# A change to a kernel

A Trainium2 kernel in Tile for eight cores. Each change is traced through the code before it is run; then its result is given, and at the end why.

## The inputs

From the reference program:

~~~python
kernel_name = 'mk_adaln_d1_jaxref_r8_e971c3'
~~~

The reference program's inputs, by name, type and shape, before any split over the cores:

~~~text
L0_attn_x: bfloat16 [1, 2048, 256]
L0_attn_w_qa: bfloat16 [256, 96]
L0_attn_q_a_norm_w: bfloat16 [96]
L0_attn_w_qb: bfloat16 [96, 3072]
L0_attn_w_kva: bfloat16 [256, 128]
L0_attn_kv_a_norm_w: bfloat16 [64]
L0_attn_w_kvb: bfloat16 [64, 4096]
L0_attn_w_o: bfloat16 [2048, 256]
L0_ffn_w_gate: bfloat16 [256, 8]
L0_ffn_wi_0: bfloat16 [8, 256, 128]
L0_ffn_wi_1: bfloat16 [8, 256, 128]
L0_ffn_wo: bfloat16 [8, 128, 256]
L0_c: bfloat16 [1, 256]
L0_wmod: bfloat16 [256, 1536]
~~~

## The kernel

This version passes the check below.

~~~python
import numpy as np
import ml_dtypes
import concourse.bass as bass
from concourse import mybir
BF = mybir.dt.bfloat16
F32 = mybir.dt.float32
ALU = mybir.AluOpType
ACTF = mybir.ActivationFunctionType
GROUPS = [list(range(8))]
S, D, H, NB = 2048, 256, 16, 16
QL, KL, DN, DR = 96, 64, 128, 64
SCALE = 1.0 / np.sqrt(192.0)
def input_shard_spec():
    ax = ("core_a", "core_b", "hbm")
    return {
        "L0_attn_w_qb": (None, ax),
        "L0_attn_w_kvb": (None, ax),
        "L0_attn_w_o": (ax, None),
    }
def _tables():
    inv = (1.0 / (10000.0 ** (np.arange(0, DR, 2, dtype=np.float32) / DR))).astype(np.float32)
    fr = np.outer(np.arange(S, dtype=np.float32), inv)
    emb = np.concatenate((fr, fr), -1)
    cos, sin = np.cos(emb), np.sin(emb)
    tok = np.concatenate((cos, sin), -1).reshape(2, 8, 8, 16, 128)
    tok = tok.transpose(2, 1, 3, 0, 4).reshape(8, 128, 2, 128)
    tra = np.stack((cos.T, sin.T), 1)
    con = np.zeros((128, 10, 128), np.float32)
    con[:, 0] = np.eye(128)
    con[:, 1] = np.triu(np.ones((128, 128)))
    for e in range(8):
        con[e, 2 + e, :] = 1.0
    b = ml_dtypes.bfloat16
    return tok.astype(b), tra.astype(b), con.astype(b)
def kernel(tc, ins, outs):
    nc = tc.nc
    out = outs[0][0]
    x = ins["L0_attn_x"][0]
    tok_np, tra_np, con_np = _tables()
    tok_d = nc.inline_tensor(tok_np, name="tok_tab")
    tra_d = nc.inline_tensor(tra_np, name="tra_tab")
    con_d = nc.inline_tensor(con_np, name="con_tab")
    with tc.sbuf_pool(name="w", bufs=1) as wp, tc.sbuf_pool(name="a", bufs=2) as ap_, \
            tc.psum_pool(name="ps", bufs=1) as pp:
        def wt(shape, dt=BF, name=None):
            return wp.tile(shape, dt, name=name)
        def mm_ps(shape, dt=F32):
            return pp.tile(shape, dt, name="mm", tag="mm", bufs=2)
        pid = nc.sync.partition_id()
        xv = x.rearrange("(b r p) d -> r b p d", r=8, p=16)
        idt = wt([128, 2, 128], name="idt")
        esel = wt([128, 8, 128], name="esel")
        xt = [wt([128, D], name=f"xt{j}") for j in range(2)]
        xo = [None, wt([64, D], name="xo2"), wt([64, D], name="xo3")]
        cs = wt([128, 2, 128], name="cs")
        cT = wt([128, 2], name="cT")
        wmA = wt([128, 2, 512], name="wmA")
        wmB = wt([128, 2, 1024], name="wmB")
        wcat = wt([128, 2, 288], name="wcat")
        wqb = wt([QL, 384], name="wqb")
        wkvb = wt([KL, 512], name="wkvb")
        wo_a = wt([128, 2, 256], name="wo_a")
        wqn_b = wt([QL, 1], name="wqn_b")
        wkn_b = wt([KL, 1], name="wkn_b")
        wqn = wt([QL, 1], F32, name="wqn")
        wkn = wt([128, 1], F32, name="wkn")
        tra = [wt([128, 2, 1024], name=f"tra{j}") for j in range(2)]
        wg = wt([128, 2, 8], name="wg")
        wi0 = [wt([128, 8, 128], name=f"wi0{k}") for k in range(2)]
        wi1 = [wt([128, 8, 128], name=f"wi1{k}") for k in range(2)]
        wo = wt([128, 8, 256], name="wo")
        wm = ins["L0_wmod"][:, :].rearrange("(k p) n -> p k n", p=128)
        nc.scalar.dma_start(out=cT[:], in_=ins["L0_c"][0].rearrange("(k p) -> p k", p=128))
        nc.scalar.dma_start(out=wmA[:], in_=wm[:, :, 0:512])
        nc.sync.dma_start(out=xt[0][:], in_=xv[bass.ds(pid, 1), 0:8])
        nc.sync.dma_start(out=idt[:], in_=con_d[:, 0:2, :])
        nc.sync.dma_start(out=wcat[:, :, 96:224], in_=ins["L0_attn_w_kva"][:, :].rearrange("(k p) n -> p k n", p=128))
        nc.sync.dma_start(out=wcat[:, :, 0:96], in_=ins["L0_attn_w_qa"][:, :].rearrange("(k p) n -> p k n", p=128))
        nc.sync.dma_start(out=cs[:], in_=tok_d[bass.ds(pid, 1)].rearrange("o p j d -> (o p) j d"))
        nc.sync.dma_start(out=xt[1][:], in_=xv[bass.ds(pid, 1), 8:16])
        nc.gpsimd.dma_start(out=wqn_b[:], in_=ins["L0_attn_q_a_norm_w"][:].rearrange("(p o) -> p o", o=1))
        nc.gpsimd.dma_start(out=wkn_b[:], in_=ins["L0_attn_kv_a_norm_w"][:].rearrange("(p o) -> p o", o=1))
        nc.sync.dma_start(out=wqb[:], in_=ins["L0_attn_w_qb"][:, :])
        nc.sync.dma_start(out=wkvb[:], in_=ins["L0_attn_w_kvb"][:, :])
        nc.sync.dma_start(out=tra[0][64:128], in_=tra_d[:, :, 0:1024])
        def after(dma, dep):
            tc.add_manual_dep(dma.ins, dep.ins.name,
                              mybir.DependencyInfo(mybir.DependencyClass.Sync, mybir.DependencyReason.DATA),
                              reason="bulk load after the gather's operands")
        def bulk1(dep):
            after(nc.sync.dma_start(out=wo_a[:], in_=ins["L0_attn_w_o"][:, :].rearrange("(h p) n -> p h n", p=128)), dep)
            after(nc.sync.dma_start(out=wmB[:], in_=wm[:, :, 512:1536]), dep)
        def bulk2(dep):
            after(nc.sync.dma_start(out=tra[1][64:128], in_=tra_d[:, :, 1024:2048]), dep)
            after(nc.sync.dma_start(out=wg[:], in_=ins["L0_ffn_w_gate"][:, :].rearrange("(k p) n -> p k n", p=128)), dep)
            after(nc.sync.dma_start(out=esel[:], in_=con_d[:, 2:10, :]), dep)
            for i in range(1, 3):
                after(nc.sync.dma_start(out=xo[i][:], in_=xv[bass.ds(pid, 1), 4 * i + 4:4 * i + 8]), dep)
            for k in range(2):
                after(nc.sync.dma_start(out=wi0[k][:], in_=ins["L0_ffn_wi_0"][:, 128 * k:128 * k + 128, :].rearrange("e p m -> p e m")), dep)
                after(nc.sync.dma_start(out=wi1[k][:], in_=ins["L0_ffn_wi_1"][:, 128 * k:128 * k + 128, :].rearrange("e p m -> p e m")), dep)
            after(nc.sync.dma_start(out=wo[:], in_=ins["L0_ffn_wo"][:, :, :].rearrange("e p n -> p e n")), dep)
        ident = idt[:, 0]
        tri = idt[:, 1]
        nhalf = wt([128, 4], F32, name="nhalf")
        nc.gpsimd.memset(nhalf[:], -0.5)
        th = wt([128, 2], F32, name="th")
        nc.scalar.activation(out=th[:], in_=cT[:], func=ACTF.Tanh, scale=0.5)
        sc2 = wt([128, 2], F32, name="sc2")
        nc.vector.scalar_tensor_tensor(out=sc2[:], in0=th[:], scalar=1.0, in1=cT[:], op0=ALU.add, op1=ALU.mult)
        sc = wt([128, 2], name="sc")
        nc.vector.tensor_scalar(out=sc[:], in0=sc2[:], scalar1=0.5, scalar2=None, op0=ALU.mult)
        mod = wt([128, 8], F32, name="mod")
        def modcols(wm_, col0, dst):
            ps = mm_ps([128, 4])
            for m in range(4):
                for k in range(2):
                    nc.tensor.matmul(ps[:, m:m + 1], wm_[:, k, col0 + 128 * m:col0 + 128 * m + 128], sc[:, k:k + 1],
                                     start=(k == 0), stop=(k == 1))
            nc.vector.tensor_copy(out=mod[:, dst:dst + 2], in_=ps[:, 0:2])
            nc.vector.tensor_scalar(out=mod[:, dst + 2:dst + 4], in0=ps[:, 2:4], scalar1=1.0, scalar2=None, op0=ALU.add)
        modcols(wmA, 0, 0)
        def rot_cols(dst, src, n):
            d = dst.rearrange("p k (i two) -> p k i two", two=2)
            s = src.rearrange("p k (i two) -> p k i two", two=2)
            nc.gpsimd.tensor_scalar(out=d[:, :, :, 0], in0=s[:, :, :, 1], scalar1=-1.0, scalar2=0.0, op0=ALU.mult, op1=ALU.add)
            nc.gpsimd.tensor_copy(out=d[:, :, :, 1], in_=s[:, :, :, 0])
        rot_cols(wcat[:, :, 224:288], wcat[:, :, 160:224], 64)
        def ln_stats(src, n, tag):
            st = ap_.tile([n, 6], F32, name="st" + tag)
            nc.vector.bn_stats(out=st[:], in_=src)
            mv = ap_.tile([n, 2], F32, name="mv" + tag)
            nc.vector.bn_aggr(out=mv[:], in_=st[:])
            ve = ap_.tile([n, 1], F32, name="ve" + tag)
            nc.vector.tensor_scalar(out=ve[:], in0=mv[:, 1:2], scalar1=1e-5, scalar2=None, op0=ALU.add)
            rs = ap_.tile([n, 1], F32, name="rs" + tag)
            nc.gpsimd.tensor_tensor(out=rs[:], in0=ve[:], in1=nhalf[0:n, 0:1], op=ALU.pow)
            return mv, rs
        def ln_apply(src, stats, mi, n, ps, tag):
            mv, rs = stats
            xn = ap_.tile([n, 256], BF, name="xn" + tag)
            nc.vector.tensor_scalar(out=xn[:], in0=src, scalar1=mv[:, 0:1], scalar2=rs[:], op0=ALU.subtract, op1=ALU.mult)
            hT = ap_.tile([128, 2, n], BF, name="hT" + tag)
            for k in range(2):
                nc.tensor.transpose(ps[:, k], xn[:, 128 * k:128 * k + 128], ident[0:n, 0:n])
            nc.vector.tensor_scalar(out=hT[:, 0], in0=ps[:, 0], scalar1=mod[:, mi + 2:mi + 3],
                                    scalar2=mod[:, mi:mi + 1], op0=ALU.mult, op1=ALU.add)
            nc.scalar.activation(out=hT[:, 1], in_=ps[:, 1], func=ACTF.Identity, scale=mod[:, mi + 3:mi + 4],
                                 bias=mod[:, mi + 1:mi + 2])
            return hT
        kq = [wt([128, 8, 256], name=f"kq{j}") for j in range(2)]
        va = [wt([128, 8, 72], name=f"va{j}") for j in range(2)]
        wvo_all = wt([128, 8, 256], name="wvo_all")
        nc.vector.memset(wkn[:], 1.0)
        nc.vector.tensor_copy(out=wkn[0:64], in_=wkn_b[:])
        nc.vector.tensor_copy(out=wqn[:], in_=wqn_b[:])
        mine = [wt([128, 256], name=f"mine{j}") for j in range(2)]
        kt = [wt([128, 128], name=f"kt{j}") for j in range(2)]
        kT = [wt([128, 4, 8, 16], name=f"kT{i}") for i in range(4)]
        wq = wt([96, 2, 128], name="wq")
        wr = wt([96, 2, 128], name="wr")
        def big(shape, dt=F32):
            return pp.tile(shape, dt, name="s", tag="s", bufs=2)
        def p1_a(j):
            return ln_stats(xt[j][:], 128, "p")
        def p1_b(j, stats):
            return ln_apply(xt[j][:], stats, 0, 128, mm_ps([128, 2, 128], BF), "p")
        def p1_c(j, hT):
            y = big([128, 288])
            for k in range(2):
                nc.tensor.matmul(y[:], hT[:, k], wcat[:, k], start=(k == 0), stop=(k == 1))
            ss = ap_.tile([128, 2], F32, name="ss")
            junk = ap_.tile([128, 96], F32, name="junk")
            nc.scalar.activation(out=junk[:], in_=y[:, 0:96], func=ACTF.Square, scale=float(96 ** -0.5), accum_out=ss[:, 0:1])
            nc.scalar.activation(out=junk[:, 0:64], in_=y[:, 96:160], func=ACTF.Square, scale=0.125, accum_out=ss[:, 1:2])
            kr = ap_.tile([128, 128], F32, name="kr")
            nc.vector.tensor_tensor(out=kr[:], in0=y[:, 160:288], in1=cs[:, j], op=ALU.mult)
            nc.vector.tensor_tensor(out=kt[j][:, 64:128], in0=kr[:, 0:64], in1=kr[:, 64:128], op=ALU.add)
            nc.vector.tensor_scalar(out=ss[:], in0=ss[:], scalar1=1e-6, scalar2=None, op0=ALU.add)
            rr = ap_.tile([128, 2], F32, name="rr")
            nc.gpsimd.tensor_tensor(out=rr[:], in0=ss[:], in1=nhalf[:, 0:2], op=ALU.pow)
            return y, rr
        def p1_d(j, y, rr):
            qn = ap_.tile([128, 96], BF, name="qn")
            nc.vector.tensor_scalar(out=kt[j][:, 0:64], in0=y[:, 96:160], scalar1=rr[:, 1:2], scalar2=None, op0=ALU.mult)
            nc.vector.tensor_scalar(out=qn[:], in0=y[:, 0:96], scalar1=rr[:, 0:1], scalar2=None, op0=ALU.mult)
            return qn
        def p1_e(j, qn):
            ps = big([128, 2, 128], BF)
            nc.tensor.transpose(ps[:, 0], kt[j][:], ident)
            nc.tensor.transpose(ps[0:96, 1], qn[:], ident)
            nc.vector.tensor_scalar(out=mine[j][:, 0:128], in0=ps[:, 0], scalar1=wkn[:], scalar2=None, op0=ALU.mult)
            return nc.scalar.activation(out=mine[j][0:96, 128:256], in_=ps[0:96, 1], func=ACTF.Copy, scale=wqn[:])
        def gather(j):
            with tc.collective(replica_groups=GROUPS, shared_outs=[kq[j][:], va[j][:]], sems=2) as cc:
                s0, s1 = cc.sems
                i0 = cc.remote_dma_broadcast_einops(kq[j][:], mine[j][:], remote_sem=s0, repeat="R p f -> S p R f")
                i1 = cc.remote_dma_broadcast_einops(va[j][:, :, 0:64], kt[j][:, 0:64], remote_sem=s1,
                                                    repeat="R (b p) l -> S (R p) b l", sizes=dict(p=16))
                cc.wait_inc(s0, i0, acquire=[kq[j][:]])
                cc.wait_inc(s1, i1, acquire=[va[j][:]])
        def kview(i):
            j, c = divmod(i, 2)
            return kq[j][:, :, 0:128].rearrange("q r (b p) -> q b r p", p=16)[:, 4 * c:4 * c + 4]
        def absorb_T():
            ps = mm_ps([128, 4, 128], BF)
            for h in range(2):
                nc.tensor.transpose(ps[:, h, 0:96], wqb[:, 192 * h:192 * h + 128], idt[0:96, 0, 0:96])
                nc.tensor.transpose(ps[:, 2 + h, 0:64], wkvb[:, 256 * h:256 * h + 128], idt[0:64, 0, 0:64])
                nc.tensor.transpose(ps[:, 2 + h, 64:128], wkvb[:, 256 * h + 128:256 * h + 256], idt[0:64, 0, 0:64])
            wT = wt([128, 4, 128], name="wT")
            nc.scalar.copy(out=wT[:, 0:2, 0:96], in_=ps[:, 0:2, 0:96])
            nc.scalar.copy(out=wT[:, 2:4], in_=ps[:, 2:4])
            return wT
        def absorb_mm():
            ps = mm_ps([128, 2, 64])
            for h in range(2):
                nc.tensor.matmul(ps[0:96, h], wT[:, h, 0:96], wT[:, 2 + h, 0:64], start=True, stop=True)
            nc.scalar.copy(out=wq[:, :, 0:64], in_=ps[0:96])
        wog = wt([128, 8, 256], name="wog")
        ga = wt([128, 256], F32, name="ga")
        gb = wt([128, 256], F32, name="gb")
        def late_weights():
            scb = wt([128, 2, 128], name="scb")
            for k in range(2):
                nc.vector.tensor_copy(out=scb[:, k], in_=sc[:, k:k + 1].broadcast_to([128, 128]))
            modcols(wmB, 256, 4)
            yield
            for col0, g, nm in ((0, ga, "ga"), (768, gb, "gb")):
                ps = mm_ps([128, 256])
                for k in range(2):
                    nc.tensor.matmul(ps[:], scb[:, k], wmB[:, k, col0:col0 + 256], start=(k == 0), stop=(k == 1))
                mg = wt([128, 256], F32, name=nm + "m")
                sg = wt([128, 256], F32, name=nm + "s")
                nc.vector.tensor_scalar(out=sg[:], in0=ps[:], scalar1=0.0, scalar2=2.0, op0=ALU.is_ge, op1=ALU.mult)
                nc.vector.tensor_scalar(out=sg[:], in0=sg[:], scalar1=-1.0, scalar2=None, op0=ALU.add)
                nc.vector.tensor_tensor(out=mg[:], in0=ps[:], in1=sg[:], op=ALU.mult)
                nc.vector.scalar_tensor_tensor(out=g[:], in0=mg[:], scalar=0.25, in1=sg[:], op0=ALU.max, op1=ALU.mult)
                yield
            ps = mm_ps([128, 256])
            for h in range(2):
                nc.tensor.matmul(ps[64 * h:64 * h + 64], wT[:, 2 + h, 64:128], wo_a[:, h], start=True, stop=True)
            wkn2 = wt([128, 1], F32, name="wkn2")
            wvo = wt([128, 256], name="wvo")
            nc.vector.tensor_copy(out=wkn2[0:64], in_=wkn_b[:])
            nc.vector.tensor_copy(out=wkn2[64:128], in_=wkn_b[:])
            nc.vector.scalar_tensor_tensor(out=wvo[:], in0=ps[:], scalar=wkn2[:], in1=ga[:], op0=ALU.mult, op1=ALU.mult)
            with tc.collective(replica_groups=GROUPS, shared_outs=[wvo_all[:]], sems=1) as cc:
                inc = cc.remote_dma_broadcast_einops(wvo_all[:], wvo[:], remote_sem=cc.sems[0], repeat="R p f -> S p R f")
                cc.wait_inc(cc.sems[0], inc, acquire=[wvo_all[:]])
            yield
            yield
            for e in range(8):
                nc.gpsimd.tensor_tensor(out=wog[:, e], in0=wo[:, e], in1=gb[:], op=ALU.mult)
        o_in = [wt([128, 8, 128], name="oin0"), wt([64, 8, 128], name="oin2"), wt([64, 8, 128], name="oin3")]
        qts = {}
        def qproj(i):
            j, c = divmod(i, 2)
            qa = kq[j][0:96, :, 128:256].rearrange("q r (b p) -> q b r p", p=16)[:, 4 * c:4 * c + 4]
            qt = ap_.tile([128, 2, 512], BF, name="qt")
            qts[i] = qt
            for h in range(2):
                p1 = mm_ps([128, 512])
                nc.tensor.matmul(p1[:], wq[:, h], qa, start=True, stop=True)
                p2 = mm_ps([128, 512])
                nc.tensor.matmul(p2[:], wr[:, h], qa, start=True, stop=True)
                nc.vector.tensor_tensor(out=qt[:, h], in0=p1[:], in1=tra[j][:, 0, 512 * c:512 * c + 512], op=ALU.mult)
                t2 = ap_.tile([128, 512], BF, name="t2")
                nc.vector.tensor_tensor(out=t2[64:128], in0=p2[64:128], in1=tra[j][64:128, 1, 512 * c:512 * c + 512], op=ALU.mult)
                nc.vector.tensor_tensor(out=qt[64:128, h], in0=qt[64:128, h], in1=t2[64:128], op=ALU.add)
                yield
        def attn(i):
            nkb = 4 * i + 4
            qt = qts[i]
            o = [pp.tile([128, 4, 65], F32, name=f"o{h}") for h in range(2)]
            ps_ = {}
            def av(kb):
                j, b = divmod(kb, 8)
                p = ps_.pop(kb)
                for h in range(2):
                    for sb in range(max(0, kb - 4 * i), 4):
                        nc.tensor.matmul(o[h][:, sb], p[:, h, 128 * sb:128 * sb + 128], va[j][:, b, 0:65],
                                         start=(kb == 0 and sb == 0), stop=(kb == 4 * i + sb), skip_group_check=True)
            for kb in range(nkb):
                q0 = 128 * max(0, kb - 4 * i)
                s = big([128, 2, 512])
                kTb = kT[kb // 4][:, kb % 4].rearrange("q r p -> q (r p)")
                for h in range(2):
                    nc.tensor.matmul(s[:, h, q0:512], kTb, qt[:, h, q0:512], start=True, stop=True)
                p = ap_.tile([128, 2, 512], BF, name="p", bufs=5)
                ps_[kb] = p
                nc.scalar.activation(out=p[:, :, q0:512], in_=s[:, :, q0:512], func=ACTF.Exp, scale=float(SCALE))
                if kb >= 4 * i:
                    for h in range(2):
                        nc.vector.tensor_tensor(out=p[:, h, q0:q0 + 128], in0=p[:, h, q0:q0 + 128], in1=tri, op=ALU.mult)
                yield
                if kb >= 2:
                    av(kb - 2)
            av(nkb - 2)
            av(nkb - 1)
            on = ap_.tile([128, 4, 128], BF, name="on")
            for h in range(2):
                rc = ap_.tile([128, 4, 1], F32, name="rc")
                nc.vector.reciprocal(out=rc[:], in_=o[h][:, :, 64:65])
                nc.vector.tensor_tensor(out=on[:, :, 64 * h:64 * h + 64], in0=o[h][:, :, 0:64],
                                        in1=rc[:].broadcast_to([128, 4, 64]), op=ALU.mult)
            dst = (o_in[0][0:64], o_in[0][64:128], o_in[1][:], o_in[2][:])[i]
            with tc.collective(replica_groups=GROUPS, shared_outs=[dst], sems=1) as cc:
                inc = cc.remote_dma_broadcast_einops(dst, on[:], remote_sem=cc.sems[0],
                                                     rearrange="R (S p) b l -> S (b p) R l", sizes=dict(p=16))
                cc.wait_inc(cc.sems[0], inc, acquire=[dst])
        def owner(w):
            n = (128, 64, 64)[w]
            nb = n // 16
            xs = xt[0] if w == 0 else xo[w]
            tag = f"o{w}"
            def psb(shape, dt=F32):
                return mm_ps(shape, dt) if w < 2 else big(shape, dt)
            oT = ap_.tile([128, 8, n], BF, name="oT" + tag, bufs=1)
            for g in range(2):
                ps = psb([128, 4, n], BF)
                for r in range(4):
                    nc.tensor.transpose(ps[:, r], o_in[w][:, 4 * g + r], ident[0:n, 0:n])
                if g == 0 or w < 2:
                    nc.vector.tensor_copy(out=oT[:, 4 * g:4 * g + 4], in_=ps[:])
                else:
                    nc.scalar.copy(out=oT[:, 4 * g:4 * g + 4], in_=ps[:])
            yield
            ps = psb([n, 256])
            for r in range(8):
                nc.tensor.matmul(ps[:], oT[:, r], wvo_all[:, r], start=(r == 0), stop=(r == 7))
            x1 = ap_.tile([n, 256], F32, name="x1" + tag, bufs=1)
            nc.vector.tensor_tensor(out=x1[:], in0=ps[:], in1=xs[:], op=ALU.add)
            stats = ln_stats(x1[:], n, tag)
            yield
            yield
            hT = ln_apply(x1[:], stats, 4, n, psb([128, 2, n], BF), tag)
            yield
            yield
            lg = psb([n, 8])
            for k in range(2):
                nc.tensor.matmul(lg[:], hT[:, k], wg[:, k], start=(k == 0), stop=(k == 1))
            ls = ap_.tile([n, 8], F32, name="ls" + tag)
            nc.vector.tensor_copy(out=ls[:], in_=lg[:])
            m8 = ap_.tile([n, 8], F32, name="m8" + tag)
            nc.vector.max(out=m8[:], in_=ls[:])
            ex = ap_.tile([n, 8], F32, name="ex" + tag)
            nc.vector.tensor_scalar(out=ex[:], in0=ls[:], scalar1=m8[:, 0:1], scalar2=None, op0=ALU.subtract)
            ee = ap_.tile([n, 8], F32, name="ee" + tag)
            nc.scalar.activation(out=ee[:], in_=ex[:], func=ACTF.Exp)
            aa, gT = [], None
            for g in range(2):
                h0 = psb([128, 4, n])
                h1 = psb([128, 4, n])
                for hh, ww in ((h0, wi0), (h1, wi1)):
                    for e in range(4):
                        for k in range(2):
                            nc.tensor.matmul(hh[:, e], ww[k][:, 4 * g + e], hT[:, k], start=(k == 0), stop=(k == 1))
                tt = ap_.tile([128, 4, n], BF, name="tt" + tag)
                nc.scalar.activation(out=tt[:], in_=h0[:], func=ACTF.Tanh, scale=0.5)
                aa_ = ap_.tile([128, 4, n], BF, name="aa" + tag)
                nc.vector.scalar_tensor_tensor(out=aa_[:], in0=tt[:], scalar=1.0, in1=h0[:], op0=ALU.add, op1=ALU.mult)
                bb_ = ap_.tile([128, 4, n], BF, name="bb" + tag)
                nc.vector.tensor_tensor(out=bb_[:], in0=aa_[:], in1=h1[:], op=ALU.mult)
                aa.append(bb_)
                if g == 0:
                    gg = ap_.tile([n, 8], F32, name="gg" + tag)
                    gs = ap_.tile([n, 1], F32, name="gs" + tag)
                    nc.vector.scalar_tensor_tensor(out=gg[:], in0=ls[:], scalar=m8[:, 1:2], in1=ee[:], op0=ALU.is_ge, op1=ALU.mult, accum_out=gs[:])
                    nc.vector.reciprocal(out=gs[:], in_=gs[:])
                    gn = ap_.tile([n, 8], BF, name="gn" + tag)
                    nc.vector.tensor_scalar(out=gn[:], in0=gg[:], scalar1=gs[:], scalar2=0.5, op0=ALU.mult, op1=ALU.mult)
                yield
                if n == 128:
                    yield
            gT = ap_.tile([8, n], BF, name="gT" + tag)
            ps = psb([8, n], BF)
            nc.tensor.transpose(ps[:], gn[:], ident[0:n, 0:n])
            nc.vector.tensor_copy(out=gT[:], in_=ps[:])
            yield
            it = ap_.tile([128, 8, n], BF, name="it" + tag, bufs=1)
            for g in range(2):
                G = psb([128, 4, n])
                for e in range(4):
                    nc.tensor.matmul(G[:, e], esel[0:8, 4 * g + e], gT[:], start=True, stop=True)
                nc.vector.tensor_tensor(out=it[:, 4 * g:4 * g + 4], in0=aa[g][:], in1=G[:], op=ALU.mult)
            yield
            ps = psb([n, 256])
            for e in range(8):
                nc.tensor.matmul(ps[:], it[:, e], wog[:, e], start=(e == 0), stop=(e == 7))
            ym = ap_.tile([n, 256], BF, name="ym" + tag, bufs=1)
            nc.vector.tensor_tensor(out=ym[:], in0=ps[:], in1=x1[:], op=ALU.add)
            ya = ap_.tile([128, nb, 256], BF, name="ya" + tag, bufs=1)
            with tc.collective(replica_groups=GROUPS, shared_outs=[ya[:]], sems=1) as cc:
                inc = cc.remote_dma_broadcast_einops(ya[:], ym[:], remote_sem=cc.sems[0],
                                                     repeat="R (b p) f -> S (R p) b f", sizes=dict(p=16))
                cc.wait_inc(cc.sems[0], inc, acquire=[ya[:]])
            r0 = (0, 1024, 1536)[w]
            nc.sync.dma_start(out=out[r0:r0 + 128 * nb].rearrange("(b q) d -> q b d", q=128), in_=ya[:])
        side = []
        def step():
            while side:
                try:
                    next(side[0])
                    return
                except StopIteration:
                    side.pop(0)
        def drive(main, start=0):
            for t, _ in enumerate(main):
                if t >= start:
                    step()
        def drain(g):
            for _ in g:
                pass
        ET = mybir.EngineType
        with tc.manual_schedule(engines={ET.PE, ET.Activation, ET.DVE, ET.Pool}):
            st0 = p1_a(0)
            for j in range(2):
                nc.gpsimd.memset(mine[j][96:128, 128:256], 0.0)
                nc.gpsimd.memset(va[j][:, :, 64:65], 1.0)
            nc.gpsimd.memset(tra[0][0:64, 0], 1.0)
            h0_ = p1_b(0, st0)
            st1 = p1_a(1)
            y0, rr0 = p1_c(0, h0_)
            nc.gpsimd.memset(wr[:], 0.0)
            h1_ = p1_b(1, st1)
            qn0 = p1_d(0, y0, rr0)
            p1_e(0, qn0)
            wT = absorb_T()
            y1, rr1 = p1_c(1, h1_)
            wqbr = wqb[:].rearrange("p (h n) -> p h n", h=2)[:, :, 128:192]
            gather(0)
            nc.gpsimd.tensor_copy(out=wq[:, :, 64:128], in_=wqbr)
            rot_cols(wr[:, :, 64:128], wqbr, 64)
            nc.gpsimd.memset(tra[1][0:64, 0], 1.0)
            absorb_mm()
            qn1 = p1_d(1, y1, rr1)
            e1 = p1_e(1, qn1)
            bulk1(e1)
            gather(1)
            nc.scalar.copy(out=kT[0][:], in_=kview(0))
            drain(qproj(0))
            nc.vector.tensor_copy(out=kT[1][:], in_=kview(1))
            bulk2(e1)
            q1 = qproj(1)
            side.append(q1)
            drive(attn(0))
            drain(q1)
            def kcopies():
                for i in (2, 3):
                    nc.vector.tensor_copy(out=kT[i][:], in_=kview(i))
                    yield
            q2, q3 = qproj(2), qproj(3)
            side.extend((q2, kcopies(), late_weights()))
            drive(attn(1), 1)
            drain(q2)
            side.append(q3)
            own0 = owner(0)
            side.append(own0)
            drive(attn(2))
            drain(q3)
            drive(attn(3))
            drain(own0)
            drain(owner(1))
            drain(owner(2))
~~~

## The check

Each version is built for the chip and then run in the instruction-level simulator with its race detector on. The run must end, and the outputs must be finite and agree with the reference within bounds. A version can fail by a data race, a semaphore race, a deadlock, NaN or inf, wrong values, a read of memory that it has not written, or a refusal by the build. The simulator fills memory that was never written with NaN and refuses most reads of bytes that still belong to an earlier tile. Tile gives a tile its slot at its first write; tiles of one tag take their slots in the order in which the code first writes them, while other ready work may be reordered; a deadlock over slots is found when the kernel is built.

## Change 1, to the kernel above

~~~diff
--- before.py
+++ after.py
@@ -24,7 +24,8 @@
     cos, sin = np.cos(emb), np.sin(emb)
     tok = np.concatenate((cos, sin), -1).reshape(2, 8, 8, 16, 128)
     tok = tok.transpose(2, 1, 3, 0, 4).reshape(8, 128, 2, 128)
-    tra = np.stack((cos.T, sin.T), 1)
+    tra = np.stack((cos.T, sin.T), 1).reshape(DR, 2, 4, 512).transpose(2, 0, 1, 3)
+    tra = np.concatenate((tra, tra), 1)
     con = np.zeros((128, 10, 128), np.float32)
     con[:, 0] = np.eye(128)
     con[:, 1] = np.triu(np.ones((128, 128)))
@@ -64,7 +65,7 @@
         wkn_b = wt([KL, 1], name="wkn_b")
         wqn = wt([QL, 1], F32, name="wqn")
         wkn = wt([128, 1], F32, name="wkn")
-        tra = [wt([128, 2, 1024], name=f"tra{j}") for j in range(2)]
+        tra = [wt([128, 2, 512], name=f"tra{j}") for j in range(4)]
         wg = wt([128, 2, 8], name="wg")
         wi0 = [wt([128, 8, 128], name=f"wi0{k}") for k in range(2)]
         wi1 = [wt([128, 8, 128], name=f"wi1{k}") for k in range(2)]
@@ -82,27 +83,34 @@
         nc.gpsimd.dma_start(out=wkn_b[:], in_=ins["L0_attn_kv_a_norm_w"][:].rearrange("(p o) -> p o", o=1))
         nc.sync.dma_start(out=wqb[:], in_=ins["L0_attn_w_qb"][:, :])
         nc.sync.dma_start(out=wkvb[:], in_=ins["L0_attn_w_kvb"][:, :])
-        nc.sync.dma_start(out=tra[0][64:128], in_=tra_d[:, :, 0:1024])
+        nc.sync.dma_start(out=tra[0][:], in_=tra_d[0])
         def after(dma, dep):
             tc.add_manual_dep(dma.ins, dep.ins.name,
                               mybir.DependencyInfo(mybir.DependencyClass.Sync, mybir.DependencyReason.DATA),
                               reason="bulk load after the gather's operands")
-        def bulk1(dep):
-            after(nc.sync.dma_start(out=wo_a[:], in_=ins["L0_attn_w_o"][:, :].rearrange("(h p) n -> p h n", p=128)), dep)
-            after(nc.sync.dma_start(out=wmB[:], in_=wm[:, :, 512:1536]), dep)
-        def bulk2(dep):
-            after(nc.sync.dma_start(out=tra[1][64:128], in_=tra_d[:, :, 1024:2048]), dep)
-            after(nc.sync.dma_start(out=wg[:], in_=ins["L0_ffn_w_gate"][:, :].rearrange("(k p) n -> p k n", p=128)), dep)
-            after(nc.sync.dma_start(out=esel[:], in_=con_d[:, 2:10, :]), dep)
-            for i in range(1, 3):
-                after(nc.sync.dma_start(out=xo[i][:], in_=xv[bass.ds(pid, 1), 4 * i + 4:4 * i + 8]), dep)
-            for k in range(2):
-                after(nc.sync.dma_start(out=wi0[k][:], in_=ins["L0_ffn_wi_0"][:, 128 * k:128 * k + 128, :].rearrange("e p m -> p e m")), dep)
-                after(nc.sync.dma_start(out=wi1[k][:], in_=ins["L0_ffn_wi_1"][:, 128 * k:128 * k + 128, :].rearrange("e p m -> p e m")), dep)
-            after(nc.sync.dma_start(out=wo[:], in_=ins["L0_ffn_wo"][:, :, :].rearrange("e p n -> p e n")), dep)
+        bulk = [
+            (wmB[:], wm[:, :, 512:1536]),
+            (wo_a[:], ins["L0_attn_w_o"][:, :].rearrange("(h p) n -> p h n", p=128)),
+            (tra[1][:], tra_d[1]),
+            (tra[2][:], tra_d[2]),
+            (wi0[0][:], ins["L0_ffn_wi_0"][:, 0:128, :].rearrange("e p m -> p e m")),
+            (wi0[1][:], ins["L0_ffn_wi_0"][:, 128:256, :].rearrange("e p m -> p e m")),
+            (wi1[0][:], ins["L0_ffn_wi_1"][:, 0:128, :].rearrange("e p m -> p e m")),
+            (wi1[1][:], ins["L0_ffn_wi_1"][:, 128:256, :].rearrange("e p m -> p e m")),
+            (wo[:], ins["L0_ffn_wo"][:, :, :].rearrange("e p n -> p e n")),
+            (wg[:], ins["L0_ffn_w_gate"][:, :].rearrange("(k p) n -> p k n", p=128)),
+            (esel[:], con_d[:, 2:10, :]),
+            (tra[3][:], tra_d[3]),
+            (xo[1][:], xv[bass.ds(pid, 1), 8:12]),
+            (xo[2][:], xv[bass.ds(pid, 1), 12:16]),
+        ]
+        def load_after(dep):
+            if bulk:
+                dst, src = bulk.pop(0)
+                after(nc.sync.dma_start(out=dst, in_=src), dep)
         ident = idt[:, 0]
         tri = idt[:, 1]
-        nhalf = wt([128, 4], F32, name="nhalf")
+        nhalf = wt([128, 2], F32, name="nhalf")
         nc.gpsimd.memset(nhalf[:], -0.5)
         th = wt([128, 2], F32, name="th")
         nc.scalar.activation(out=th[:], in_=cT[:], func=ACTF.Tanh, scale=0.5)
@@ -131,10 +139,9 @@
             nc.vector.bn_stats(out=st[:], in_=src)
             mv = ap_.tile([n, 2], F32, name="mv" + tag)
             nc.vector.bn_aggr(out=mv[:], in_=st[:])
-            ve = ap_.tile([n, 1], F32, name="ve" + tag)
-            nc.vector.tensor_scalar(out=ve[:], in0=mv[:, 1:2], scalar1=1e-5, scalar2=None, op0=ALU.add)
             rs = ap_.tile([n, 1], F32, name="rs" + tag)
-            nc.gpsimd.tensor_tensor(out=rs[:], in0=ve[:], in1=nhalf[0:n, 0:1], op=ALU.pow)
+            nc.gpsimd.tensor_scalar(out=rs[:], in0=mv[:, 1:2], scalar1=1e-5, scalar2=None, op0=ALU.add)
+            nc.gpsimd.tensor_tensor(out=rs[:], in0=rs[:], in1=nhalf[0:n, 0:1], op=ALU.pow)
             return mv, rs
         def ln_apply(src, stats, mi, n, ps, tag):
             mv, rs = stats
@@ -154,11 +161,14 @@
         nc.vector.memset(wkn[:], 1.0)
         nc.vector.tensor_copy(out=wkn[0:64], in_=wkn_b[:])
         nc.vector.tensor_copy(out=wqn[:], in_=wqn_b[:])
+        ya = [wt([128, n, 256], name=f"ya{n}{k}") for k, n in enumerate((8, 4, 4))]
+        o_in = [wt([128, 8, 128], name="oin0"), wt([64, 8, 128], name="oin2"), wt([64, 8, 128], name="oin3")]
         mine = [wt([128, 256], name=f"mine{j}") for j in range(2)]
         kt = [wt([128, 128], name=f"kt{j}") for j in range(2)]
         kT = [wt([128, 4, 8, 16], name=f"kT{i}") for i in range(4)]
-        wq = wt([96, 2, 128], name="wq")
-        wr = wt([96, 2, 128], name="wr")
+        wn = wt([96, 128], name="wn")
+        wc = wt([96, 2, 64], name="wc")
+        wr = wt([96, 2, 64], name="wr")
         def big(shape, dt=F32):
             return pp.tile(shape, dt, name="s", tag="s", bufs=2)
         def p1_a(j):
@@ -176,9 +186,9 @@
             kr = ap_.tile([128, 128], F32, name="kr")
             nc.vector.tensor_tensor(out=kr[:], in0=y[:, 160:288], in1=cs[:, j], op=ALU.mult)
             nc.vector.tensor_tensor(out=kt[j][:, 64:128], in0=kr[:, 0:64], in1=kr[:, 64:128], op=ALU.add)
-            nc.vector.tensor_scalar(out=ss[:], in0=ss[:], scalar1=1e-6, scalar2=None, op0=ALU.add)
             rr = ap_.tile([128, 2], F32, name="rr")
-            nc.gpsimd.tensor_tensor(out=rr[:], in0=ss[:], in1=nhalf[:, 0:2], op=ALU.pow)
+            nc.gpsimd.tensor_scalar(out=rr[:], in0=ss[:], scalar1=1e-6, scalar2=None, op0=ALU.add)
+            nc.gpsimd.tensor_tensor(out=rr[:], in0=rr[:], in1=nhalf[:, 0:2], op=ALU.pow)
             return y, rr
         def p1_d(j, y, rr):
             qn = ap_.tile([128, 96], BF, name="qn")
@@ -191,14 +201,14 @@
             nc.tensor.transpose(ps[0:96, 1], qn[:], ident)
             nc.vector.tensor_scalar(out=mine[j][:, 0:128], in0=ps[:, 0], scalar1=wkn[:], scalar2=None, op0=ALU.mult)
             return nc.scalar.activation(out=mine[j][0:96, 128:256], in_=ps[0:96, 1], func=ACTF.Copy, scale=wqn[:])
+        cc, sems = None, []
+        def send(dst, src, **pat):
+            sem = sems.pop(0)
+            inc = cc.remote_dma_broadcast_einops(dst, src, remote_sem=sem, **pat)
+            cc.wait_inc(sem, inc, acquire=[dst])
         def gather(j):
-            with tc.collective(replica_groups=GROUPS, shared_outs=[kq[j][:], va[j][:]], sems=2) as cc:
-                s0, s1 = cc.sems
-                i0 = cc.remote_dma_broadcast_einops(kq[j][:], mine[j][:], remote_sem=s0, repeat="R p f -> S p R f")
-                i1 = cc.remote_dma_broadcast_einops(va[j][:, :, 0:64], kt[j][:, 0:64], remote_sem=s1,
-                                                    repeat="R (b p) l -> S (R p) b l", sizes=dict(p=16))
-                cc.wait_inc(s0, i0, acquire=[kq[j][:]])
-                cc.wait_inc(s1, i1, acquire=[va[j][:]])
+            send(kq[j][:], mine[j][:], repeat="R p f -> S p R f")
+            send(va[j][:, :, 0:64], kt[j][:, 0:64], repeat="R (b p) l -> S (R p) b l", sizes=dict(p=16))
         def kview(i):
             j, c = divmod(i, 2)
             return kq[j][:, :, 0:128].rearrange("q r (b p) -> q b r p", p=16)[:, 4 * c:4 * c + 4]
@@ -216,7 +226,7 @@
             ps = mm_ps([128, 2, 64])
             for h in range(2):
                 nc.tensor.matmul(ps[0:96, h], wT[:, h, 0:96], wT[:, 2 + h, 0:64], start=True, stop=True)
-            nc.scalar.copy(out=wq[:, :, 0:64], in_=ps[0:96])
+            nc.scalar.copy(out=wn[:], in_=ps[0:96].rearrange("p h n -> p (h n)"))
         wog = wt([128, 8, 256], name="wog")
         ga = wt([128, 256], F32, name="ga")
         gb = wt([128, 256], F32, name="gb")
@@ -245,30 +255,34 @@
             nc.vector.tensor_copy(out=wkn2[0:64], in_=wkn_b[:])
             nc.vector.tensor_copy(out=wkn2[64:128], in_=wkn_b[:])
             nc.vector.scalar_tensor_tensor(out=wvo[:], in0=ps[:], scalar=wkn2[:], in1=ga[:], op0=ALU.mult, op1=ALU.mult)
-            with tc.collective(replica_groups=GROUPS, shared_outs=[wvo_all[:]], sems=1) as cc:
-                inc = cc.remote_dma_broadcast_einops(wvo_all[:], wvo[:], remote_sem=cc.sems[0], repeat="R p f -> S p R f")
-                cc.wait_inc(cc.sems[0], inc, acquire=[wvo_all[:]])
+            send(wvo_all[:], wvo[:], repeat="R p f -> S p R f")
             yield
             yield
             for e in range(8):
                 nc.gpsimd.tensor_tensor(out=wog[:, e], in0=wo[:, e], in1=gb[:], op=ALU.mult)
-        o_in = [wt([128, 8, 128], name="oin0"), wt([64, 8, 128], name="oin2"), wt([64, 8, 128], name="oin3")]
         qts = {}
         def qproj(i):
             j, c = divmod(i, 2)
             qa = kq[j][0:96, :, 128:256].rearrange("q r (b p) -> q b r p", p=16)[:, 4 * c:4 * c + 4]
             qt = ap_.tile([128, 2, 512], BF, name="qt")
             qts[i] = qt
+            t = []
+            for k, w in enumerate((wc, wr)):
+                ps = mm_ps([128, 512])
+                nc.tensor.matmul(ps[:], w[:].rearrange("p h n -> p (h n)"), qa, start=True, stop=True)
+                t_ = ap_.tile([128, 512], BF, name=f"t{k}")
+                nc.vector.tensor_tensor(out=t_[:], in0=ps[:], in1=tra[i][:, k], op=ALU.mult)
+                t.append(t_)
+            pn = mm_ps([128, 512])
+            nc.tensor.matmul(pn[:], wn[:], qa, start=True, stop=True)
+            yield
             for h in range(2):
-                p1 = mm_ps([128, 512])
-                nc.tensor.matmul(p1[:], wq[:, h], qa, start=True, stop=True)
-                p2 = mm_ps([128, 512])
-                nc.tensor.matmul(p2[:], wr[:, h], qa, start=True, stop=True)
-                nc.vector.tensor_tensor(out=qt[:, h], in0=p1[:], in1=tra[j][:, 0, 512 * c:512 * c + 512], op=ALU.mult)
-                t2 = ap_.tile([128, 512], BF, name="t2")
-                nc.vector.tensor_tensor(out=t2[64:128], in0=p2[64:128], in1=tra[j][64:128, 1, 512 * c:512 * c + 512], op=ALU.mult)
-                nc.vector.tensor_tensor(out=qt[64:128, h], in0=qt[64:128, h], in1=t2[64:128], op=ALU.add)
-                yield
+                if i == 0:
+                    nc.scalar.copy(out=qt[0:64, h], in_=pn[64 * h:64 * h + 64])
+                else:
+                    nc.vector.tensor_copy(out=qt[0:64, h], in_=pn[64 * h:64 * h + 64])
+                nc.vector.tensor_tensor(out=qt[64:128, h], in0=t[0][64 * h:64 * h + 64], in1=t[1][64 * h:64 * h + 64], op=ALU.add)
+            yield
         def attn(i):
             nkb = 4 * i + 4
             qt = qts[i]
@@ -289,10 +303,13 @@
                     nc.tensor.matmul(s[:, h, q0:512], kTb, qt[:, h, q0:512], start=True, stop=True)
                 p = ap_.tile([128, 2, 512], BF, name="p", bufs=5)
                 ps_[kb] = p
-                nc.scalar.activation(out=p[:, :, q0:512], in_=s[:, :, q0:512], func=ACTF.Exp, scale=float(SCALE))
+                for h in ((0, 1), (slice(0, 2),))[i + kb > 0]:
+                    ex = nc.scalar.activation(out=p[:, h, q0:512], in_=s[:, h, q0:512], func=ACTF.Exp, scale=float(SCALE))
                 if kb >= 4 * i:
-                    for h in range(2):
-                        nc.vector.tensor_tensor(out=p[:, h, q0:q0 + 128], in0=p[:, h, q0:q0 + 128], in1=tri, op=ALU.mult)
+                    nc.vector.tensor_tensor(out=p[:, :, q0:q0 + 128], in0=p[:, :, q0:q0 + 128],
+                                            in1=idt[:, 1:2].broadcast_to([128, 2, 128]), op=ALU.mult)
+                if kb % 2 == 0 or i == 0:
+                    load_after(ex)
                 yield
                 if kb >= 2:
                     av(kb - 2)
@@ -305,10 +322,7 @@
                 nc.vector.tensor_tensor(out=on[:, :, 64 * h:64 * h + 64], in0=o[h][:, :, 0:64],
                                         in1=rc[:].broadcast_to([128, 4, 64]), op=ALU.mult)
             dst = (o_in[0][0:64], o_in[0][64:128], o_in[1][:], o_in[2][:])[i]
-            with tc.collective(replica_groups=GROUPS, shared_outs=[dst], sems=1) as cc:
-                inc = cc.remote_dma_broadcast_einops(dst, on[:], remote_sem=cc.sems[0],
-                                                     rearrange="R (S p) b l -> S (b p) R l", sizes=dict(p=16))
-                cc.wait_inc(cc.sems[0], inc, acquire=[dst])
+            send(dst, on[:], rearrange="R (S p) b l -> S (b p) R l", sizes=dict(p=16))
         def owner(w):
             n = (128, 64, 64)[w]
             nb = n // 16
@@ -390,13 +404,9 @@
                 nc.tensor.matmul(ps[:], it[:, e], wog[:, e], start=(e == 0), stop=(e == 7))
             ym = ap_.tile([n, 256], BF, name="ym" + tag, bufs=1)
             nc.vector.tensor_tensor(out=ym[:], in0=ps[:], in1=x1[:], op=ALU.add)
-            ya = ap_.tile([128, nb, 256], BF, name="ya" + tag, bufs=1)
-            with tc.collective(replica_groups=GROUPS, shared_outs=[ya[:]], sems=1) as cc:
-                inc = cc.remote_dma_broadcast_einops(ya[:], ym[:], remote_sem=cc.sems[0],
-                                                     repeat="R (b p) f -> S (R p) b f", sizes=dict(p=16))
-                cc.wait_inc(cc.sems[0], inc, acquire=[ya[:]])
+            send(ya[w][:], ym[:], repeat="R (b p) f -> S (R p) b f", sizes=dict(p=16))
             r0 = (0, 1024, 1536)[w]
-            nc.sync.dma_start(out=out[r0:r0 + 128 * nb].rearrange("(b q) d -> q b d", q=128), in_=ya[:])
+            nc.sync.dma_start(out=out[r0:r0 + 128 * nb].rearrange("(b q) d -> q b d", q=128), in_=ya[w][:])
         side = []
         def step():
             while side:
@@ -413,35 +423,33 @@
             for _ in g:
                 pass
         ET = mybir.EngineType
-        with tc.manual_schedule(engines={ET.PE, ET.Activation, ET.DVE, ET.Pool}):
+        shared = [t[:] for t in (*kq, *ya, *o_in, wvo_all)] + [t[:, :, 0:64] for t in va]
+        with tc.manual_schedule(engines={ET.PE, ET.Activation, ET.DVE, ET.Pool}), \
+                tc.collective(replica_groups=GROUPS, shared_outs=shared, sems=12) as cc:
+            sems = list(cc.sems)
             st0 = p1_a(0)
             for j in range(2):
                 nc.gpsimd.memset(mine[j][96:128, 128:256], 0.0)
                 nc.gpsimd.memset(va[j][:, :, 64:65], 1.0)
-            nc.gpsimd.memset(tra[0][0:64, 0], 1.0)
             h0_ = p1_b(0, st0)
             st1 = p1_a(1)
             y0, rr0 = p1_c(0, h0_)
-            nc.gpsimd.memset(wr[:], 0.0)
             h1_ = p1_b(1, st1)
             qn0 = p1_d(0, y0, rr0)
             p1_e(0, qn0)
+            gather(0)
             wT = absorb_T()
             y1, rr1 = p1_c(1, h1_)
             wqbr = wqb[:].rearrange("p (h n) -> p h n", h=2)[:, :, 128:192]
-            gather(0)
-            nc.gpsimd.tensor_copy(out=wq[:, :, 64:128], in_=wqbr)
-            rot_cols(wr[:, :, 64:128], wqbr, 64)
-            nc.gpsimd.memset(tra[1][0:64, 0], 1.0)
+            nc.gpsimd.tensor_copy(out=wc[:], in_=wqbr)
+            rot_cols(wr[:], wqbr, 64)
             absorb_mm()
             qn1 = p1_d(1, y1, rr1)
             e1 = p1_e(1, qn1)
-            bulk1(e1)
             gather(1)
             nc.scalar.copy(out=kT[0][:], in_=kview(0))
             drain(qproj(0))
             nc.vector.tensor_copy(out=kT[1][:], in_=kview(1))
-            bulk2(e1)
             q1 = qproj(1)
             side.append(q1)
             drive(attn(0))
~~~

### Trace

1. The hunks, in order.
 - `_tables`: `tra` becomes (4, 128, 2, 512), with the 64 rotary rows repeated.
 - Tiles: `tra` becomes four `[128, 2, 512]` tiles. `tra[0]` is loaded whole from `tra_d[0]`.
 - `bulk1`/`bulk2` become a 14-entry list `bulk`, popped by `load_after(dep)`. `nhalf` shrinks to 2 columns.
 - `ln_stats`, `p1_c`: the epsilon add moves to GpSimd, into `rs` and `rr`.
 - `ya` and `o_in` move to pool `w`. `wq` is replaced by `wn` `[96,128]` and `wc` `[96,2,64]`; `wr` becomes `[96,2,64]`.
 - `send` replaces every collective block and pops from `sems`.
 - `absorb_mm` writes `wn`. `qproj` does three matmuls on tag `mm`, with new tags `t0`, `t1`.
 - `attn`: split first exp, one masked multiply, `load_after(ex)`.
 - `owner`: `ya[w]` through `send`. Driver: one collective with `sems=12`, `gather(0)` earlier, some memsets and both bulk calls gone.

2. Table layout. `np.stack` gives (64, 2, 2048); the reshape gives (64, 2, 4, 512); the transpose gives (4, 64, 2, 512); the concatenate on axis 1 gives (4, 128, 2, 512). `tra_d[0]` is (128, 2, 512), equal to the tile. Block i holds tokens 512i to 512i+511, which equals the old 1024j+512c. Rows 64 to 127 repeat rows 0 to 63, as two heads stacked on partitions need. Closed.

3. The GpSimd operands. `rs` is written from `mv[:, 1:2]` in SBUF, then raised to -0.5 in place. `rr` likewise from `ss`. No PSUM operand is touched, and each partition stays with its own Q7 core, so the warning in the Trainium skill (GPSIMD Engine Reference) about partitions written by a different core does not apply. `nhalf[:, 0:2]` is the widest use and fits two columns.

4. Semaphores. `gather` pops 2 twice, making 4; `late_weights` pops 1, making 5; four `attn` calls make 9; three `owner` calls make 12. `sems=12` matches. `cc` and `sems` are rebound in `kernel`'s own scope, and `send` reads them from that scope at call time, so neither is still `None` or empty. Each semaphore serves one send and one wait. The shared parts of `va` are columns 0:64, disjoint from the memset of column 64. Closed.

5. `qproj` arithmetic. `wc` flattened gives PSUM rows 64h+n, multiplied by cos in `tra[i][:, 0]`; `wr` likewise by sin in `tra[i][:, 1]`. The add takes `t[0][64h:64h+64]` and `t[1][64h:64h+64]`, both inputs starting at the same partition, and writes rows 64:128 of `qt`. `pn` row 64h+n goes to `qt[0:64, h]`. All are what `wq` and the ones-filled table rows gave before. `wn` is fully written by `absorb_mm`, `wc` and `wr` by the two GpSimd steps before `qproj(0)`, so the removed memset of `wr` is not missed. Tag `mm` has two slots: the third matmul reuses the first's slot after the DVE multiply by cos, which depends on nothing later. No cycle here.

6. PSUM: `s` takes two banks times two, `mm` two, `o0` and `o1` one each (4·65·4 = 1040 bytes). That is eight, unchanged.

7. The loads. The old `bulk2(e1)` stood before `q1 = qproj(1)`, so it issued the load of `tra[1]` ahead of every read of it. Now the only writer of `tra[1]` is entry index 2 of `bulk`. Question: is that entry popped before `qproj(1)` reads it?
 - `load_after` is called only in `attn`, under `if kb % 2 == 0 or i == 0:`.
 - In `attn(0)`, kb=0 pops `wmB`, kb=1 pops `wo_a`, kb=2 pops `tra[1]`, kb=3 pops `tra[2]`.
 - `side.append(q1)` precedes `drive(attn(0))`, whose `start` is 0. At t=0 the main generator has reached the yield of kb=0, with only `wmB` issued, and `step()` calls `next(q1)`.
 - `q1` then runs from its start to its first yield, which contains `nc.vector.tensor_tensor(out=t_[:], in0=ps[:], in1=tra[i][:, k], op=ALU.mult)` with i=1, for k=0 and k=1.

 So the code reads `tra[1]` two trips before its first write is issued. The tile has bufs=1, no memset remains (the memset of `tra[1][0:64, 0]` is gone), and no other line writes it. A dependency tracker that works in code order can make the later DMA wait for this read, but cannot make this read wait for a write that comes afterwards. The read is of bytes never written.

8. `tra[2]`: popped at kb=3 of `attn(0)`. `q2` is first stepped in `drive(attn(1), 1)`. In order.

9. `tra[3]`, entry 11. `attn(1)` pops at kb=0,2,4,6 the entries 4 to 7. `attn(2)` pops at kb=0 `wo`, 2 `wg`, 4 `esel`, 6 `tra[3]`, 8 and 10 the two `xo`. In `attn(1)`, seven steps take `q2` twice, `kcopies` twice and `late_weights` through its third yield. In `attn(2)`, t=0 and t=1 take the fourth and fifth yields; at t=2 `late_weights` does the `wog` products and ends, and the same `step()` starts `q3`. `q3` reads `tra[3]` at t=2, four trips before kb=6. That is a second fault of the same kind.

10. The other list entries. `wo` is issued at kb=0 of `attn(2)`, before `wog` at t=2. `wmB` and `wo_a` come before `late_weights`. `own0` begins at t=4 and reaches `wg` at t=9, after kb=2; `esel` comes later still. The two `xo` loads are issued before `owner(1)` starts. All in order.

11. The exp and the mask. At i=0, kb=0 the tuple gives h=0 then 1; otherwise one slice of both heads. `idt[:, 1:2].broadcast_to([128, 2, 128])` matches the `p` slice. Both exp forms assign `ex`, so `load_after` has an instruction.

12. Weighing. The read of `tra[1]` in `qproj(1)` is met first and follows from generator order alone, on every schedule; the read of `tra[3]` comes later. Its direct form is a read of memory never written. Less likely, since a slot comes only at the first write, the build could report it as a stuck allocation, or the NaN fill could be what is reported. The forecast is a failure by reading unwritten memory.

Verdict before the run: it reads memory that it has not written, or goes out of bounds (chance of passing: 3 in 100).

### Result

The version read memory that it had not written, or went out of bounds.

~~~text
concourse.bass_interp.WorkerFailure: Worker process crashed during simulation: 1 (exit code 1), 2 (exit code 1), 3 (exit code 1), 4 (exit code 1), 5 (exit code 1), 6 (exit code 1), 7 (exit code 1), 8 (exit code 1)
Worker 1 raised RuntimeError: Attempt to read data for sbuf tensor tra1_124 (id: 25) accessed memory that's uninitialized
(The other workers' errors are in this exception's `raised`, and on stderr.)
~~~

## Trying a fix

Step 7 found this fault: tensor `tra1_124` in the message is `tra[1]`, read in `qproj(1)` before list entry 2 is issued, on all eight workers. Its load must be entry 0. Step 9's same slip needs `tra[3]` at entry 9 or earlier. Reordering `bulk` supplies both.

~~~diff
--- before.py
+++ after.py
@@ -90,7 +90,7 @@
                               reason="bulk load after the gather's operands")
         bulk = [
+            (tra[1][:], tra_d[1]),
             (wmB[:], wm[:, :, 512:1536]),
             (wo_a[:], ins["L0_attn_w_o"][:, :].rearrange("(h p) n -> p h n", p=128)),
-            (tra[1][:], tra_d[1]),
             (tra[2][:], tra_d[2]),
             (wi0[0][:], ins["L0_ffn_wi_0"][:, 0:128, :].rearrange("e p m -> p e m")),
@@ -99,7 +99,7 @@
             (wi1[1][:], ins["L0_ffn_wi_1"][:, 128:256, :].rearrange("e p m -> p e m")),
             (wo[:], ins["L0_ffn_wo"][:, :, :].rearrange("e p n -> p e n")),
+            (tra[3][:], tra_d[3]),
             (wg[:], ins["L0_ffn_w_gate"][:, :].rearrange("(k p) n -> p k n", p=128)),
             (esel[:], con_d[:, 2:10, :]),
-            (tra[3][:], tra_d[3]),
             (xo[1][:], xv[bass.ds(pid, 1), 8:12]),
             (xo[2][:], xv[bass.ds(pid, 1), 12:16]),
~~~

`tra[1]` is now issued at kb=0 of `attn(0)`, before that trip's `step()`, and `tra[3]` at kb=2 of `attn(2)`, before `q3` starts. The dependency added to each is only on an exp already issued, so no cycle appears. `wg` moves to kb=4 and `esel` to kb=6, still before `own0` reads them at t=9 and later. No space or semaphore count changes. The remaining risk is a fault in the single collective that the early stop hid. Chance of passing: 84 in 100.

The patched version passed the check.

The run confirms that the order of `bulk` was the fault; the patched version was not run on a chip, and no run tested the `tra[3]` hunk alone. The patch cures the fault. It issues `wmB` and `wo_a` one trip later, and `wg` and `esel` two trips later, since `attn(2)` pops only on even kb. With the old order of `bulk`, one `load_after(e1)` before `q1 = qproj(1)` would pop only `wmB`; by the code, three such calls would issue the load of `tra[1]` in time, but no run tried that. Eight workers crashed and only Worker 1's error is printed; that all eight read `tra[1]` too early follows from the code they share.

## Why change 1 failed

Tile can order a read only after writes that the code has already made, so a load must be written before the first read of its tile. Before the change `qproj(1)` read `tra[0]`, whose load stood at the top of the kernel, and `bulk2(e1)` gave that order for the old `tra[1]`, first read in `qproj(2)`. On the chip nothing in the code would make the multiply wait: it would take whatever bytes the slot held for cos and sin, so nothing would make the rotary half of that query block right.

The trace in hindsight. Step 7 decided it and holds. Step 1 errs in one detail: `o_in` does not move to pool `w`, since `wt` already made it there; only its line moves, and only `ya` changes pool. The message settles step 12's doubt: the build went through, and the simulator reported the read itself, not a stuck allocation or NaN.

Step 9's second fault follows from the code but stopped no run. The patched version lacks it: `tra[3]` is tenth in the list and pops at kb=2 of `attn(2)`, in the same trip as its first read and ahead of it.

To carry over. When fixed-place loads become a list popped once per loop trip while other generators are stepped in the same loop, run the generators by hand and compare each entry's pop trip with the first trip that reads its tile; where the two are the same trip, check that the pop comes first in it.
